# A change to a kernel

A Trainium2 kernel in raw Bass. Each change is traced through the code before it is run; then its result is given, and at the end why.

## The inputs

From the reference program:

~~~python
kernel_name = 'mk_flamingo_gated_d4_seqx_r4_c39a11'
~~~

The reference program's inputs, by name, type and shape:

~~~text
x: float32 [2, 1024, 256]
ctx_1024: float32 [2, 77, 256]
g_xattn: float32 [4]
g_ffn: float32 [4]
L0_ffn_w_gate: float32 [704, 256]
L0_ffn_w_up: float32 [704, 256]
L0_ffn_w_down: float32 [256, 704]
L1_xattn_Wq: float32 [256, 256]
L1_xattn_bq: float32 [256]
L1_xattn_Wk: float32 [256, 256]
L1_xattn_bk: float32 [256]
L1_xattn_Wv: float32 [256, 256]
L1_xattn_bv: float32 [256]
L1_xattn_We: float32 [256, 256]
L1_xattn_be: float32 [256]
L1_ffn_W1: float32 [256, 1024]
L1_ffn_b1: float32 [1024]
L1_ffn_W2: float32 [1024, 256]
L1_ffn_b2: float32 [256]
L2_xattn_ln_gamma: float32 [256]
L2_xattn_ln_beta: float32 [256]
L2_xattn_w_q: float32 [256, 1024]
L2_xattn_w_kv: float32 [256, 2048]
L2_xattn_w_out: float32 [1024, 256]
L2_xattn_b_out: float32 [256]
L2_xattn_gate: float32 [1]
L2_ffn_kernel: float32 [256, 256]
L2_ffn_bias: float32 [256]
L2_ffn_a: float32 [256, 16]
L2_ffn_b: float32 [16, 256]
L3_xattn_Wq: float32 [256, 256]
L3_xattn_bq: float32 [256]
L3_xattn_Wk: float32 [256, 256]
L3_xattn_bk: float32 [256]
L3_xattn_Wv: float32 [256, 256]
L3_xattn_bv: float32 [256]
L3_xattn_Wo: float32 [256, 256]
L3_xattn_bo: float32 [256]
L3_ffn_gate_w: float32 [16, 256]
L3_ffn_w_gate: float32 [16, 256, 128]
L3_ffn_w_up: float32 [16, 256, 128]
L3_ffn_w_down: float32 [16, 128, 256]
L3_ffn_sw_gate: float32 [256, 128]
L3_ffn_sw_up: float32 [256, 128]
L3_ffn_sw_down: float32 [128, 256]
~~~

## The kernel

This version passes the check below. Parts that the changes do not touch are left out, as marked.

~~~python
from contextlib import ExitStack
import concourse.bass as bass
from concourse import mybir
from concourse.alu_op_type import AluOpType as ALU
F32 = mybir.dt.float32
F32R = mybir.dt.float32r
BF16 = mybir.dt.bfloat16
I32 = mybir.dt.int32
ACT = mybir.ActivationFunctionType
AX_X = mybir.AxisListType.X
AX_XY = mybir.AxisListType.XY
RMAX = bass.bass_isa.ReduceOp.max
P = 128
D = 256
KD = D // P
B, S = 2, 1024
T = B * S // P
TB = T // B
SK = 77
H = 16
HK = H * SK
KT = -(-HK // P)
# ... lines 23 to 27 left out
NM1 = 1024 // P
NE = 16
EH = 128
LAST_SPLIT = 10
G = 4
GT = T // G
# ... lines 34 to 40 left out
class Count:
    def __init__(self, sem=None):
        self.sem, self.base, self.k, self.odd = sem, 0, 0, 0
# ... lines 44 to 60 left out
def has(t):
    return not isinstance(t, int) or 0 <= t < T
def wait(eng, sem, value):
    if not (isinstance(value, int) and value <= 0):
        eng.wait_ge(sem, value)
def pipeline(eng, first, step, counts=(), last=T):
# ... lines 67 to 71 left out
    looped(eng, counts, (T - 6) // 2, pair)
    for s in range(T - 2, last + 1):
        step(s, s % 2)
def flamingo(nc, x_in, ctx_t, ctx_r, gates, tables, attn_in, bias_rows, fp4_in, ffn1_in, ffn2_in, moe_in,
             v_pairs, out):
    with ExitStack() as stack:
# ... lines 78 to 80 left out
        def sem(name):
            return enter(nc.semaphore(name))
        x = sb("x", [P, T * D])
# ... lines 84 to 86 left out
        pmask = sb("pmask", [P, KT, 3])
# ... lines 88 to 95 left out
        b1c = sb("b1c", [P, NM1])
# ... lines 97 to 110 left out
        work, work_at = region("work", 8960)
# ... lines 112 to 129 left out
        A, crow, Vb, Wo = {}, {}, {}, {}
        at = [0]
        A[2] = carve(zone2, at, (KD, B * HK))
        crow[2] = carve(zone2, at, (B * HK,), BF16, 96)
        wo_at = at[0]
        Wo[2] = carve(zone2, at, (8, D))
        Vb[2] = carve(zone2, at, (B * KT * 3 * VW[2],))
# ... lines 137 to 139 left out
        A[3] = carve(zone13, at, (KD, B * HK))
        for l in (1, 3):
            crow[l] = carve(zone13, at, (B * HK,), BF16, 96)
            Vb[l] = carve(zone13, at, (B * KT * 3 * VW[l],))
            Wo[l] = carve(zone13, at, (2, D))
        zone13_used = at[0]
        at = [0]
        A[1] = carve(early, at, (KD, B * HK))
# ... lines 148 to 153 left out
        W2 = carve(early, at, (NM1, D))
        w12_raw = early[:, FP4_END:FP4_END + 4096]
        w12_lo = rounded("w12_lo", early_at, FP4_END, [P, 4096])
        w12_hi = rounded("w12_hi", early_at, KD * B * HK, [P, 4096])
        a2_raw = zone2[:, 0:KD * B * HK]
        a2_lo = rounded("a2_lo", zone2_at, 0, [P, KD * B * HK])
        a2_hi = rounded("a2_hi", early_at, 0, [P, KD * B * HK])
        a3_raw = zone13[:, 0:KD * B * HK]
        a3_lo = rounded("a3_lo", zone13_at, 0, [P, KD * B * HK])
        a3_hi = rounded("a3_hi", zone2_at, 0, [P, KD * B * HK])
        a1_raw = early[:, 0:KD * B * HK]
        a1_lo = rounded("a1_lo", early_at, 0, [P, KD * B * HK])
        A1_HI_AT = 5888
        a1_hi = (rounded("a1_hi0", work_at, A1_HI_AT, [P, B * HK]),
                 rounded("a1_hi1", early_at, KD * B * HK, [P, B * HK]))
        A_PARTS = {1: ([(a1_hi[0], 0), (a1_hi[1], 0)], [(a1_lo, k * B * HK) for k in range(KD)]),
                   2: tuple([(a, k * B * HK) for k in range(KD)] for a in (a2_hi, a2_lo)),
                   3: tuple([(a, k * B * HK) for k in range(KD)] for a in (a3_hi, a3_lo))}
        wo_raw = zone2[:, wo_at:wo_at + 8 * D]
        wo_lo = rounded("wo_lo", zone2_at, wo_at, [P, 8 * D])
        at = [KD * B * HK]
# ... lines 175 to 182 left out
        x_hi = rounded("x_hi", zone13_at, 0, [P, KD, T * P])
        x_lo = rounded("x_lo", zone13_at, KD * T * P, [P, KD, T * P])
        bank = [enter(nc.psum_tensor(f"bank{n}", [P, 512], F32)) for n in range(8)]
        ld = {n: sem(f"ld_{n}") for n in ("x", "const", "ctx", "gate", "bias", "a2", "a3", "a1", "fp4_gate", "fp4_up", "fp4_down", "gate_w", "w1",
                                          "ffn2", "moe", "sel", "vout3", "vout1", "vout2", "vin3", "vin1", "vin2")}
        stage_done = sem("stage_done")
        NENG = 5
        nstage = {}
        def end_stage(eng, name):
            eng.drain().then_inc(stage_done, 1)
            nstage[name] = nstage.get(name, 0) + 1
            eng.wait_ge(stage_done, NENG * nstage[name])
        vector_waits_taken = sem("vector_waits_taken")
        tensor_waits_taken = sem("tensor_waits_taken")
        pool_waits_taken = sem("pool_waits_taken")
        w_hi_done = sem("w_hi_done")
        w_lo_done = sem("w_lo_done")
        HI_BEFORE = {"A1": 0, "W12": 4, "A2": 4 + 16, "Wo": 20 + T, "A3": 24 + T, "experts": 24 + 2 * T}
        LO_BEFORE = {w: n - 2 for w, n in HI_BEFORE.items()}
        a1_lo_by_vector = sem("a1_lo_by_vector")
        chain = sem("vector_chain")
        chain_n = Count(chain)
        pool_chain = sem("pool_chain")
        def link(dve, instruction):
            instruction.then_inc(chain, 1)
            dve.wait_ge(chain, chain_n.up())
        def settle(eng, taken=vector_waits_taken):
            eng.sem_inc(taken, 1)
        def stage_sems(name, *names):
            return {n: sem(f"{name}_{n}") for n in names}
        FRONT = ("stat_ready", "rstd_ready", "xn_ready", "tr_filled", "tr_copied")
        set_s = stage_sems("setup", "dve_filled", "dve_read", "act_filled", "act_read", "hi_done", "kb_ready",
                           "vp_zero", "vb_ready")
        q_s = stage_sems("fp4w", "m_ready", "pool_ready", "vector_ready", "misc", "amax", "gw",
                         "tanh", "bias_hi")
        a_s = {l: stage_sems(f"att{l}", *FRONT, "s_ready", "s_read", "exp_done", "y_ready", "y_read",
                             *(("o_ready", "on_ready", "hi_done") if l else ())) for l in range(4)}
        f_s = {0: stage_sems("ffn0", *FRONT, "gu_ready", "silu_done", "h_done", "m_ready", "hq_ready",
# ... lines 221 to 228 left out
        def ln_stats(dve, t, slot, s, twice=False):
            link(dve, dve.bn_stats(st[:, slot, :], xt(t)))
            settle(dve)
            link(dve, dve.bn_aggr(mv[:, slot, :], st[:, slot, :]))
            mul, add = (1.0 + EPS, EPS * EPS) if twice else (1.0, EPS)
            dve.tensor_scalar(ve[:, slot:slot + 1], mv[:, slot, 1:2], mul, add, ALU.mult,
                              ALU.add).then_inc(s["stat_ready"], 1)
        def ln_root(pool, t, slot, s):
            wait(pool, s["stat_ready"], t + 1)
            pool.tensor_tensor(rstd[:, slot:slot + 1], ve[:, slot:slot + 1], mhalf[:, 0:1],
                               ALU.pow).then_inc(s["rstd_ready"], 1)
        def ln_apply(dve, t, slot, s, dst):
# ... lines 241 to 246 stand in the diff
            at = 0
            for src, rows in blocks:
                n = src.shape[0]
                last = pe.transpose(dst[0:rows, at:at + n], src, ident[0:n, 0:n])
                at += n
            last.then_inc(s["tr_filled"], 1)
            tr.up()
        def take(act, s, tr, dst, rows, cols, banks, shape=None):
            src = bank[banks[tr.odd]][0:rows, 0:cols]
            if shape:
                src = src.rearrange("p (a b) -> p a b", a=shape)
            act.wait_ge(s["tr_filled"], tr.up())
            act.copy(dst, src).then_inc(s["tr_copied"], 1)
        at = [0]
        xn = [carve(work, at, (D,)) for _ in range(2)]
        xnT = [carve(work, at, (KD, P)) for _ in range(2)]
        common = at[0]
        prob = [carve(work, at, (KT * P,)) for _ in range(2)]
        probT = carve(work, at, (KT, P))
        onorm = carve(work, at, (1024,))
        onormT = carve(work, [at[0] - 3 * D], (2, P))
        assert at[0] <= A1_HI_AT and A1_HI_AT + B * HK <= 8960 - 2 * D
# ... lines 269 to 293 left out
        parts = carve(work, at, (T * P,), BF16, 96)
# ... lines 295 to 302 left out
        def setup_layout():
            got = {l: {} for l in (1, 2, 3)}
            def put(l, names, slab, at):
                for name in names:
                    n = H * WIDTH[l] // P
                    shape, rows = {"WqT": ((n, D), P), "Wq": ((KD, 1024), P), "Wk": ((KD, n * P), P),
# ... lines 309 to 311 left out
                                   "vp": ((B * KT, WIDTH[l]), P)}[name]
# ... lines 313 to 339 left out
        before, total = {}, 0
# ... lines 341 to 499 left out
        def setup_pool(pool, l):
            b, e, nt, hpt = setup_buffers(l)
            pool.wait_ge(ld[f"vin{l}"], 16 * 4)
            vb = Vb[l].rearrange("p (b t s e) -> p b t s e", b=B, t=KT, s=3)
            for bb in range(B):
                for j in range(3):
                    pool.tensor_tensor(vb[:, bb, :, j, 0:e], b["vp"][:, bb * KT:(bb + 1) * KT, :],
                                       pmask[:, :, j:j + 1].to_broadcast([P, KT, e]), ALU.mult)
# ... lines 508 to 510 left out
        def setup_sync(sp, l):
# ... lines 512 to 514 left out
            for bb in range(B):
                sp.dma_start(v_pairs[l][bb * HK:(bb + 1) * HK, :].rearrange("(h k) e -> k h e", h=H),
                             b["v"][:, bb, :].rearrange("k (h e) -> k h e", h=H)).then_inc(ld[f"vout{l}"], 16)
            sp.wait_ge(ld[f"vout{l}"], 32)
            full = HK // P
            for bb in range(B):
                sp.dma_start(b["vp"][:, bb * KT:bb * KT + full, :],
                             v_pairs[l][bb * HK:bb * HK + full * P, :].rearrange("(t p) e -> p t e", p=P)
                             ).then_inc(ld[f"vin{l}"], 16)
                sp.dma_start(b["vp"][0:HK - full * P, bb * KT + full, :],
                             v_pairs[l][bb * HK + full * P:(bb + 1) * HK, :]).then_inc(ld[f"vin{l}"], 16)
        def load_attention(sp, l):
            b, e, nt, hpt = setup_buffers(l)
            src = attn_in[l]
            for name, ap in src.items():
                if name == "n":
                    continue
                dst = Wo[l] if name == "Wo" else b[name]
                sp.dma_start(dst, ap).then_inc(ld[f"a{l}"], 16)
        def fp4_scale(dve, src, sc, inv, apply=True):
# ... lines 535 to 565 left out
        def quantise_vector(dve, pieces):
            s = q_s
            for n in pieces:
# ... lines 569 to 702 left out
        def expert_place(e):
            return e + NE + 1 - LAST_SPLIT if not isinstance(e, int) or e < LAST_SPLIT else e - LAST_SPLIT
        def weight_parts(w, n):
            if w == "A1":
                at, c = n % 2 * B * HK + n // 2 * HK, n // 2 * HK
                return a1_raw[:, at:at + HK], a1_hi[n % 2][:, c:c + HK], a1_lo[:, at:at + HK]
            if w == "W12" and n % 2 == 0:
                return tuple(a[:, 0:2048].rearrange("p (a b) -> p a b", a=KD)[:, :, n // 2 * P:(n // 2 + 1) * P]
                             for a in (w12_raw, w12_hi, w12_lo))
            if w == "W12":
                at, width = 2048 + n // 2 * D, D
            elif w == "experts":
                at, width = expert_place(n) * EW, EW
            else:
                width = 8 * D // 4 if w == "Wo" else KD * B * HK // T
                at = n * width
            return tuple(a[:, bass.ds(at, width)] for a in
                         {"W12": (w12_raw, w12_hi, w12_lo), "A2": (a2_raw, a2_hi, a2_lo),
                          "A3": (a3_raw, a3_hi, a3_lo), "Wo": (wo_raw, wo_hi, wo_lo),
                          "experts": (ew_raw, ew_hi, ew_lo)}[w])
# ... lines 723 to 731 left out
        def att0_tensor(pe):
            s, tr = a_s[0], Count()
            def step(t, p):
# ... lines 735 to 745 left out
                if has(t + 1):
                    pe.wait_ge(s["xn_ready"], t + 2)
                    transposes(pe, s, tr, [(xn[1 - p][:, k * P:(k + 1) * P], P) for k in range(KD)], TR34)
# ... lines 749 to 756 left out
        def att0_scalar(act):
            s, tr = a_s[0], Count()
            def step(t, p):
                if has(t - 1):
                    take(act, s, tr, probT[0:SK, 0, :], SK, P, TR34)
                if has(t + 1):
                    take(act, s, tr, xnT[1 - p], P, D, TR34, KD)
                if has(t):
                    act.wait_ge(s["s_read"], t + 1)
                    act.activation(prob[p][:, 0:SK], bank[p][:, 0:SK], ACT.Exp,
                                   bias=small[:, p:p + 1]).then_inc(s["exp_done"], 1)
            pipeline(act, -1, step, [(tr, 4)])
            end_stage(act, "act")
# ... lines 770 to 775 stand in the diff
                                      negate=True).then_inc(s["s_read"], 1)
                if has(t + 1):
                    ln_apply(dve, t + 1, 1 - p, s, xn[1 - p]).then_inc(s["xn_ready"], 1)
                if has(t + 2):
                    ln_stats(dve, t + 2, p, s)
                if has(t - 1):
                    y = bank[6 + p]
                    dve.wait_ge(s["y_ready"], t)
                    link(dve, dve.reciprocal(small[:, 2:3], y[:, D:D + 1]))
                    link(dve, dve.tensor_tensor(small[:, 3:4], small[:, 2:3], tg[:, 0:1], ALU.mult))
                    dve.scalar_tensor_tensor(xt(t - 1), y[:, 0:D], small[:, 3:4], xt(t - 1), ALU.mult,
# ... lines 787 to 796 stand in the diff
                split_pool(pool, w, n)
            with pool.Fori(first, T // 2) as i:
                for p in range(2):
                    ln_root(pool, 2 * i + p, p, s)
                if behind:
                    for p in range(2):
# ... lines 803 to 808 stand in the diff
        def value_items(l):
            return [(g, k, max(tile_heads(k)[0], h0), min(tile_heads(k)[1], h1 - 1))
                    for g, (h0, h1) in enumerate(OUT_BANKS[l]) for k in range(KT)
                    if max(tile_heads(k)[0], h0) <= min(tile_heads(k)[1], h1 - 1)]
        def att_tensor(pe, l):
            s, tr = a_s[l], Count()
            no, nt, vw = len(OUT_BANKS[l]), H * WIDTH[l] // P, VW[l]
            on_units, row = max(1, nt // 4), {1: 0, 2: 2, 3: 4}[l]
            def scores(t, p, j):
                h0, h1 = SCORE_BANKS[j]
                wait(pe, s["s_read"], 3 * t - 2 + j)
                n, col = (h1 - h0) * SK, (t // TB) * HK + h0 * SK
# ... lines 821 to 826 left out
            def project(t, unit):
                pe.wait_ge(s["tr_copied"], unit)
                wait(pe, s["y_read"], t - 2)
                for k in range(nt):
                    for i, (o, w) in enumerate(three((onT_hi, onT_lo), (wo_hi, wo_lo)) if l == 2 else ((onormT, Wo[l]),)):
# ... lines 832 to 835 left out
            def values(t, p, units):
                v0 = ((t - 1) // TB) * KT * 3 * vw
# ... lines 838 to 852 left out
            def step(t, p):
                if l == 1 and isinstance(t, int) and t in (0, 3):
                    pe.wait_ge(*((a1_lo_by_vector, 2) if t == 0 else (w_lo_done, 2)))
                if has(t):
                    pe.wait_ge(s["tr_copied"], tr.n)
                    scores(t, p, 0)
                if has(t - 2):
                    for u in range(on_units):
                        n = min(4, nt)
                        pe.wait_ge(s["on_ready"], no * (t - 2) + (1 if no == 1 else 2 + u))
                        transposes(pe, s, tr, [(onorm[:, k * P:(k + 1) * P], P) for k in range(n * u, n * u + n)], TR34)
                    on_unit = tr.n
                units = []
                for j in range(3):
                    if has(t) and j < 2:
                        scores(t, p, j + 1)
                    if has(t - 1):
                        if j == 0:
                            pe.wait_ge(s["exp_done"], t)
                        transposes(pe, s, tr, [(prob[1 - p][:, k * P:(k + 1) * P], P) for k in range(*PT_CHUNKS[j])],
                                   TR34)
                        units.append(tr.n)
                if has(t + 1):
                    pe.wait_ge(s["xn_ready"], t + 2)
                    transposes(pe, s, tr, [(xn[1 - p][:, k * P:(k + 1) * P], P) for k in range(KD)], TR34)
                if l == 2 and isinstance(t, int) and t == 2:
                    pe.wait_ge(w_lo_done, LO_BEFORE["Wo"] + 4)
                if has(t - 2):
                    project(t, on_unit)
                if has(t - 1):
                    values(t, p, units)
            pipeline(pe, -1, step, [(tr, 2 * (4 + on_units))], T + 1)
            end_stage(pe, "pe")
        def att_scalar(act, l):
            s, tr = a_s[l], Count()
            on_units = max(1, H * WIDTH[l] // P // 4)
            def take_high(dst, n):
                src = bank[TR34[tr.odd]][:, 0:n * P].rearrange("p (a b) -> p a b", a=n)
                act.wait_ge(s["tr_filled"], tr.up())
                act.copy(dst, src).then_inc(s["hi_done"], 1)
            def step(t, p):
                if l == 1 and isinstance(t, int) and t == -1:
                    for n in range(2):
                        split_scalar(act, "A1", n)
# ... lines 897 to 908 left out
                if isinstance(t, int) and t == -1:
                    for w, n in {1: [("A1", 2), ("A1", 3)], 2: [("Wo", n) for n in range(4)], 3: []}[l]:
                        split_scalar(act, w, n)
                if has(t):
                    act.wait_ge(s["s_read"], 3 * t + 3)
                    act.activation(prob[p][:, 0:HK], prob[p][:, 0:HK], ACT.Exp).then_inc(s["exp_done"], 1)
                if l == 3 and (not isinstance(t, int) or 4 <= t < 14):
                    split_scalar(act, "experts", t - 4)
            if l == 3:
                act.wait_ge(ld["moe"], 16)
            pipeline(act, -1, step, [(tr, 2 * (4 + on_units))], T + 1)
            end_stage(act, "act")
        def att_vector(dve, l):
            s, tr, his = a_s[l], Count(), Count()
# ... lines 923 to 927 left out
                src = bank[TR34[tr.odd]][:, 0:n * P].rearrange("p (a b) -> p a b", a=n)
                tr.up()
                dve.wait_ge(s["hi_done"], his.up())
                dve.tensor_tensor(dst, src, hi.bitcast(F32), ALU.subtract).then_inc(s["tr_copied"], 1)
            def step(t, p):
                def shift(j):
                    h0, h1 = SCORE_BANKS[j]
                    n = h1 - h0
                    sc = bank[j][:, 0:n * SK].rearrange("p (h k) -> p h k", h=n)
                    dve.wait_ge(s["s_ready"], 3 * t + j + 1)
                    link(dve, dve.tensor_reduce(mx[:, h0:h1], sc, AX_X, ALU.max))
# ... lines 939 to 944 stand in the diff
                    tr.up()
                elif has(t - 2):
                    for u in range(on_units):
                        take_low(onT_lo[:, 4 * u:4 * u + 4, :], onT_hi[:, 4 * u:4 * u + 4, :], 4)
                for j in range(3 if has(t - 1) else 0):
# ... lines 950 to 960 stand in the diff
                        raw, hi, lo = weight_parts("A1", n)
                        dve.wait_ge(w_hi_done, n + 1)
                        dve.tensor_tensor(lo, raw, hi.bitcast(F32), ALU.subtract).then_inc(a1_lo_by_vector, 1)
                if has(t + 1):
                    take_low(xT_lo[1 - p][:], xT_hi[1 - p][:], KD)
                if has(t - 2):
                    dve.wait_ge(s["y_ready"], t - 1)
                    dve.scalar_tensor_tensor(xt(t - 2), bank[7][:, 0:D], gate, xt(t - 2), ALU.mult,
                                             ALU.add).then_inc(s["y_read"], 1)
                if has(t - 1):
                    for g, (h0, h1) in enumerate(OUT_BANKS[l]):
# ... lines 972 to 978 left out
            pipeline(dve, -2, step, [(tr, 2 * (4 + on_units)), (his, 6 if l == 2 else 2), (chain_n, 2 * (3 + 2 + no))], T + 1)
# ... lines 980 to 982 left out
        def ffn0_tensor(pe):
            s, tr = f_s[0], Count()
            def step(t, p):
# ... lines 986 to 1011 left out
                if has(t + 1):
                    pe.wait_ge(s["xn_ready"], t + 2)
                    transposes(pe, s, tr, [(xq[1 - p][:, k * P:(k + 1) * P], P) for k in range(KD)], TR45)
            pipeline(pe, -1, step, [(tr, 6)], T + 1)
            end_stage(pe, "pe")
        def ffn0_scalar(act):
            s, tr = f_s[0], Count()
# ... lines 1019 to 1022 left out
                if has(t):
                    wait(act, s["h_done"], t)
                    act.wait_ge(s["gu_ready"], 2 * t + 1)
                    for c in range(2):
                        last = act.activation(sg[:, c, :], bank[c][:, 0:HALF], ACT.Silu)
                    last.then_inc(s["silu_done"], 1)
                if has(t + 1):
                    take(act, s, tr, xnT[1 - p], P, D, TR45, KD)
            pipeline(act, -1, step, [(tr, 6)], T + 1)
            end_stage(act, "act")
        NH, NX = FI // QB, D // QB
        def ffn0_vector(dve):
# ... lines 1035 to 1040 stand in the diff
                    fp4_scale(dve, xn[q], sc, inv)
                    link(dve, fp4_steps(dve, xn[q], xm[q], inv))
                    link(dve, dve.tensor_tensor(xn[q], xn[q], xm[q], ALU.add))
                    link(dve, dve.tensor_tensor(xn[q], xn[q], xm[q], ALU.subtract))
                    dve.tensor_tensor(xq[q].rearrange("p (a b) -> p a b", b=QB),
                                      xn[q].rearrange("p (a b) -> p a b", b=QB),
                                      sc[:, :, None].to_broadcast([P, NX, QB]), ALU.mult).then_inc(s["xn_ready"], 1)
                if has(t):
                    dve.wait_ge(s["silu_done"], t + 1)
                    dve.wait_ge(s["gu_ready"], 2 * t + 2)
                    wait(dve, s["hq_ready"], t - 1)
                    for c in range(2):
                        ins = dve.tensor_tensor(hy[p][:, c * HALF:(c + 1) * HALF], bank[2 + c][:, 0:HALF],
                                                sg[:, c, :], ALU.mult)
                        if c == 1:
                            ins.then_inc(s["h_done"], 1)
                    dve.wait_ge(s["h_done"], t + 1)
# ... lines 1058 to 1064 stand in the diff
                    dve.scalar_tensor_tensor(xt(t - 2), bank[6 + p][:, 0:D], tg[:, 4:5], xt(t - 2), ALU.mult,
                                             ALU.add).then_inc(s["y_read"], 1)
            pipeline(dve, -2, step, [(chain_n, 2 * (1 + 8 + 5 + 2))], T + 1)
            end_stage(dve, "dve")
        def ffn0_pool(pool):
            s = f_s[0]
            pc = Count(pool_chain)
            pc.base = 1 + 2 * len(POOL_PIECES)
            def plink(ins):
                ins.then_inc(pool_chain, 1)
                pool.wait_ge(pool_chain, pc.up())
            def finish(y, m, dst, sc, n):
                plink(pool.tensor_tensor(y, y, m, ALU.add))
                plink(pool.tensor_tensor(y, y, m, ALU.subtract))
                return pool.tensor_tensor(dst.rearrange("p (a b) -> p a b", b=QB),
                                          y.rearrange("p (a b) -> p a b", b=QB),
                                          sc[:, :, None].to_broadcast([P, n, QB]), ALU.mult)
# ... lines 1082 to 1093 stand in the diff
            pe.wait_ge(s["xn_ready"], t + 1)
            wait(pe, s["tr_copied"], tr.n)
            for k in range(KD):
                last = pe.transpose(bank[5][:, k * P:(k + 1) * P], xn[j % 2][:, k * P:(k + 1) * P], ident[:])
            last.then_inc(s["tr_filled"], 1)
            tr.up()
        def group_front_vector(dve, s, j, t0):
            if j < GT:
                ln_stats(dve, t0 + j, j, s)
# ... lines 1103 to 1111 stand in the diff
                    extra(t // GT)
            with pool.Fori(2, G) as g:
                for j in range(GT):
                    ln_root(pool, g * GT + j, j, s)
                if extra:
                    extra(g)
# ... lines 1118 to 1123 stand in the diff
            for j in range(GT):
                group_transposes(pe, s, tr, j, j)
            def up(g, at, m, first=False):
                if first:
                    pe.wait_ge(w_lo_done, LO_BEFORE["W12"] + 2 * m + 1)
                wait(pe, s["relu_done"], NM1 * g + m - 1)
                passes = [(w, a, k) for w, a in ((w12_hi, xg_hi), (w12_hi, xg_lo), (w12_lo, xg_hi))
                          for k in range(KD)]
                for n, (w, a, k) in enumerate(passes):
                    last = pe.matmul(bank[m % 2][:], w[:, k * 1024 + m * P:k * 1024 + (m + 1) * P],
                                     a[:, k, bass.ds(at, 512)], start=n == 0, stop=n == len(passes) - 1)
                last.then_inc(s["h_ready"], 1)
            def down(g, m, first=False):
                if first:
                    pe.wait_ge(w_lo_done, LO_BEFORE["W12"] + 2 * m + 2)
                pe.wait_ge(s["lo_done"], NM1 * g + m + 1)
# ... lines 1140 to 1148 left out
                if m == NM1 - 1:
# ... lines 1150 to 1153 left out
            def group(g, at, front, first=False):
                pe.wait_ge(s["tr_copied"], tr.n)
                for m in range(NM1):
# ... lines 1157 to 1159 left out
                    elif not first:
                        down(g - 1, NM1 - 2 + m)
# ... lines 1162 to 1164 left out
            pe.wait_ge(w_lo_done, LO_BEFORE["W12"] + 2 * NM1)
            looped(pe, [(tr, GT)], G - 2, lambda i: group(i + 1, i * -512 + 512, True))
            group(G - 1, (G - 1) % 2 * 512, False)
            down(G - 1, NM1 - 2)
            down(G - 1, NM1 - 1)
            end_stage(pe, "pe")
        def ffn1_scalar(act):
            s, tr = f_s[1], Count()
            def take_tile(at, j):
                act.wait_ge(s["tr_filled"], tr.up())
                act.copy(xg_hi[:, :, bass.ds(at + j * P, P)], bank[5][:, 0:D].rearrange("p (a b) -> p a b", a=KD)
                         ).then_inc(s["x_hi_done"], 1)
            def unit(g, m):
                n = NM1 * g + m + 1
# ... lines 1179 to 1184 left out
            def group(g, next_at, front, pieces=()):
                for m in range(NM1):
# ... lines 1187 to 1189 left out
                    for n in pieces[m:m + 1]:
                        split_scalar(act, "A2", n)
            act.wait_ge(ld["w1"], 32)
            for n in range(NM1):
                split_scalar(act, "W12", n)
            for j in range(GT):
                take_tile(0, j)
            for n in range(NM1, 2 * NM1):
                split_scalar(act, "W12", n)
            group(0, 512, True, range(NM1))
            looped(act, [(tr, GT)], G - 2, lambda i: group(i + 1, i * 512, True))
            group(G - 1, None, False, range(NM1, 2 * NM1))
            end_stage(act, "act")
# ... lines 1203 to 1209 stand in the diff
                    cols = bass.ds(at + j * P, P)
                    dve.wait_ge(s["x_hi_done"], g1 * GT + j + 1)
                    dve.tensor_tensor(xg_lo[:, :, cols], bank[5][:, 0:D].rearrange("p (a b) -> p a b", a=KD),
                                      xg_hi[:, :, cols].bitcast(F32), ALU.subtract).then_inc(s["tr_copied"], 1)
            def residual(g):
                dve.wait_ge(s["y_ready"], g + 1)
                for j in range(GT):
                    t = g * GT + j
                    dve.scalar_tensor_tensor(xt(t), bank[6 + j // 2][:, (j % 2) * D:(j % 2 + 1) * D], tg[:, 5:6],
                                             xt(t), ALU.mult, ALU.add).then_inc(s["y_read"], 1)
            def group(g, next_at, front, first=False):
                for m in range(NM1):
                    if front:
                        side(g + 1, next_at, m)
                    dve.wait_ge(s["hi_done"], NM1 * g + m + 1)
                    dve.tensor_tensor(r_lo[m % 2][:], rf[m % 2], r_hi[m % 2][:].bitcast(F32),
                                      ALU.subtract).then_inc(s["lo_done"], 1)
                    if m == 1 and not first:
                        residual(g - 1)
            for m in range(NM1):
                side(0, 0, m)
# ... lines 1231 to 1236 stand in the diff
            s, tr = f_s[2], Count()
            def step(t, p):
                if has(t + 1):
                    pe.wait_ge(s["xn_ready"], t + 2)
                    transposes(pe, s, tr, [(xn[1 - p][:, k * P:(k + 1) * P], P) for k in range(KD)], TR34)
                if has(t):
                    pe.wait_ge(s["tr_copied"], tr.n - 1 if has(t + 1) else tr.n)
                    wait(pe, s["y_read"], t - 1)
                    for k in range(KD):
                        pe.matmul(bank[6 + p][:, 0:D], xnT[p][:, k, :], W2f[:, k, :], start=k == 0, stop=False)
                    pe.matmul(bank[6 + p][:, 0:D], ones3[:], brow[:, 3 * D:4 * D], start=False,
                              stop=True).then_inc(s["y_ready"], 1)
            pipeline(pe, -1, step, [(tr, 2)])
            end_stage(pe, "pe")
        def ffn2_scalar(act):
            s, tr = f_s[2], Count()
            def step(t, p):
                if has(t + 1):
                    wait(act, s["y_ready"], t)
                    take(act, s, tr, xnT[1 - p], P, D, TR34, KD)
                if has(t):
                    split_scalar(act, "A3", t)
            pipeline(act, -1, step, [(tr, 2)])
            end_stage(act, "act")
# ... lines 1261 to 1270 stand in the diff
                    dve.scalar_tensor_tensor(xt(t - 1), bank[7 - p][:, 0:D], tg[:, 6:7], xt(t - 1), ALU.mult,
                                             ALU.add).then_inc(s["y_read"], 1)
            pipeline(dve, -2, step, [(chain_n, 4)])
            end_stage(dve, "dve")
        NU = NE + 1
        XT_AT, LG_AT, BT_AT, Z_AT, SIG_AT, TOP_AT, CT_AT, SPLIT_AT = range(2, 6), 7, 9, 10, 10, 11, 13, 14
        def prev_unit(g, e):
            return NU * g + e + 1 - (1 if e == 0 else 3 if e == 1 else 2)
        def slot(e):
            return 2 if e == NE else e % 2
        def weights(part, e, which, k=0):
            at = expert_place(e) * EW + which * KD * EH
            return part[:, at:at + D] if which == 2 else part[:, at + k * EH:at + (k + 1) * EH]
        def moe_tensor(pe):
            s, tr = f_s[3], Count()
            def side(g1, e):
                if e in XT_AT:
                    group_transposes(pe, s, tr, g1 * GT + e - 2, e - 2)
                if e == LG_AT:
                    pe.wait_ge(s["tr_copied"], tr.n)
                    cols = bass.ds(g1 * 512, 512)
# ... lines 1292 to 1295 left out
                    last.then_inc(s["tr_filled"], 1)
                    tr.up()
                if e == BT_AT:
# ... lines 1299 to 1303 left out
                    last.then_inc(s["tr_filled"], 1)
                    tr.up()
                if e == CT_AT:
                    pe.wait_ge(s["comb_ready"], g1 + 1)
# ... lines 1308 to 1310 left out
                    last.then_inc(s["tr_filled"], 1)
                    tr.up()
            def gate_up(g, e):
                if isinstance(g, int) and g == 0 and e >= LAST_SPLIT:
                    pe.wait_ge(w_lo_done, LO_BEFORE["experts"] + e + 1)
# ... lines 1316 to 1364 left out
        def moe_scalar(act):
            s, tr = f_s[3], Count()
            def side(g1, e):
                if e in XT_AT:
                    t = g1 * GT + e - 2
                    act.wait_ge(s["tr_filled"], tr.up())
                    act.copy(x_hi[:, :, bass.ds(t * P, P)], bank[5][:, 0:D].rearrange("p (a b) -> p a b", a=KD)
                             ).then_inc(s["x_hi_done"], 1)
                if e == LG_AT:
                    act.wait_ge(s["tr_filled"], tr.up())
                    act.copy(lgT, bank[5][0:NE, :]).then_inc(s["tr_copied"], 1)
                if e == BT_AT:
                    act.wait_ge(s["tr_filled"], tr.up())
                    act.copy(lg, bank[5][:, 0:GT * NE].rearrange("p (a b) -> p a b", a=GT)
                             ).then_inc(s["tr_copied"], 1)
                if e == SIG_AT:
                    act.wait_ge(s["z_ready"], g1 + 1)
                    act.activation(lg, lg, ACT.Sigmoid).then_inc(s["sig_done"], 1)
                if e == CT_AT:
                    act.wait_ge(s["tr_filled"], tr.up())
# ... lines 1385 to 1392 left out
            def group(g, front, first=False):
                for e in range(NU):
# ... lines 1395 to 1397 left out
                    if first and e < NU - LAST_SPLIT:
                        split_scalar(act, "experts", LAST_SPLIT + e)
# ... lines 1400 to 1402 left out
            looped(act, [(tr, 7)], G - 2, lambda i: group(i + 1, True))
            group(G - 1, False)
            end_stage(act, "act")
        def moe_vector(dve):
            s = f_s[3]
            dve.memset(comb, 0.0)
            link(dve, dve.tensor_copy(gw_hi[:], gwT[:]))
            dve.tensor_tensor(gw_lo[:], gwT[:], gw_hi[:].bitcast(F32), ALU.subtract).then_inc(s["gw_ready"], 1)
            def side(g1, e):
                if e - 1 in XT_AT:
                    t = g1 * GT + e - 3
                    cols = bass.ds(t * P, P)
# ... lines 1415 to 1421 stand in the diff
                    link(dve, dve.scalar_tensor_tensor(n2, mv[:, :, 1], float(D), rstd[:], ALU.mult, ALU.mult))
                    link(dve, dve.tensor_tensor(n2, n2, rstd[:], ALU.mult))
                    dve.tensor_scalar(n2, n2, 1e-24, None, ALU.max).then_inc(s["n2_ready"], 1)
                if e == Z_AT:
                    dve.wait_ge(s["rn_ready"], g1 + 1)
                    dve.wait_ge(s["tr_copied"], 7 * g1 + 6)
                    dve.tensor_tensor(lg, lg, small[:, 4:8, None].to_broadcast([P, GT, NE]),
                                      ALU.mult).then_inc(s["z_ready"], 1)
                if e == TOP_AT:
                    dve.wait_ge(s["sig_done"], g1 + 1)
                    settle(dve)
                    for j in range(GT):
# ... lines 1434 to 1447 left out
                if e == SPLIT_AT:
                    dve.wait_ge(s["tr_copied"], 7 * g1 + 7)
                    dst = parts[:, bass.ds(g1 * 512, 512)]
                    two, one = (parts[0:n, bass.ds(g1 * 512, 512)] for n in (64, 32))
# ... lines 1452 to 1456 left out
            def unit(g, e, between):
# ... lines 1458 to 1467 left out
                between()
# ... lines 1469 to 1489 left out
        def moe_pool_extra(pool):
            s = f_s[3]
            def extra(g):
                wait(pool, s["n2_ready"], g + 1)
                pool.tensor_tensor(small[:, 4:8], small[:, 0:4], mhalf[:], ALU.pow).then_inc(s["rn_ready"], 1)
            return extra
# ... lines 1496 to 1498 left out
        def _(sp):
# ... lines 1500 to 1536 left out
            sp.dma_start(out.rearrange("(t p) d -> p t d", p=P),
                         x[:].rearrange("p (t d) -> p t d", t=T)).then_inc(ld["x"], 16)
# ... lines 1539 to 1582 left out
        def _(dve):
# ... lines 1584 to 1587 left out
            setup_vector(dve, "kv", 1)
            quantise_vector(dve, (4, 5))
            setup_vector(dve, "bias", 1)
            misc_vector(dve)
            dve.wait_ge(ld["x"], 16)
            att0_vector(dve)
            ffn0_vector(dve)
            att_vector(dve, 1)
            ffn1_vector(dve)
            att_vector(dve, 2)
            ffn2_vector(dve)
            att_vector(dve, 3)
            moe_vector(dve)
        def zero_pads(pool):
            for q in prob:
                pool.memset(q[:, HK:KT * P], 0.0)
        @block.gpsimd
        def _(pool):
            pool.memset(mhalf[:], -0.5)
            pool.memset(ones3[:], 0.0).then_inc(pool_chain, 1)
            pool.wait_ge(pool_chain, 1)
            for r in range(3):
                pool.memset(ones3[32 * r:32 * r + 1, :], 1.0)
            pool.dma_start(sel[:], tables["sel"]).then_inc(ld["sel"], 16)
            for l in (3, 1, 2):
                pool.memset(scratch[l]["vp"][64:128], 0.0).then_inc(set_s["vp_zero"], 1)
            pool.wait_ge(ld["const"], 16 * NCONST)
# ... lines 1615 to 1629 stand in the diff
    import numpy as np
    import concourse.bacc as bacc
    from concourse.bass_utils import run_bass_kernel_spmd
    i = {k: np.asarray(v) for k, v in inputs.items()}
    nc = bacc.Bacc("TRN2", target_bir_lowering=False, num_devices=1)
    arrays = {}
    def dram(name, a):
        a = np.ascontiguousarray(a)
        arrays[f"in_{name}"] = a
        return nc.dram_tensor(f"in_{name}", a.shape, mybir.dt.from_np(a.dtype), kind="ExternalInput").ap()
    def by_partition(w):
        return w.reshape(-1, P, w.shape[-1]).transpose(1, 0, 2)
    ctx = i["ctx_1024"]
    ctx_t = dram("ctx_t", by_partition(ctx.reshape(B * SK, D).T))
# ... lines 1644 to 1646 left out
    pair = np.arange(KT * P).reshape(KT, P)
    first = np.array([tile_heads(t)[0] for t in range(KT)])
    slot = pair // SK - first[:, None]
    pmask = ((slot[:, :, None] == np.arange(3)) & (pair[:, :, None] < HK)).transpose(1, 0, 2)
# ... lines 1651 to 1662 left out
    def columns(v):
        return v.reshape(-1, P).T
    def attention(l, wq, wk, wv, wo, **more):
        got = {"WqT": dram(f"WqT{l}", by_partition(wq.T)), "Wk": dram(f"Wk{l}", by_partition(wk)),
               "Wv": dram(f"Wv{l}", by_partition(wv)), "Wo": dram(f"Wo{l}", by_partition(wo))}
# ... lines 1668 to 1673 left out
    attn_in = {
# ... lines 1675 to 1679 left out
        3: attention(3, i["L3_xattn_Wq"].T, i["L3_xattn_Wk"].T, i["L3_xattn_Wv"].T, i["L3_xattn_Wo"].T,
# ... lines 1681 to 1691 left out
    ffn2_in = [dram("k_in", by_partition(i["L2_ffn_kernel"])), dram("a_in", i["L2_ffn_a"].T),
# ... lines 1693 to 1697 left out
    experts = np.concatenate([experts_up(i["L3_ffn_w_gate"], i["L3_ffn_sw_gate"]),
                              experts_up(i["L3_ffn_w_up"], i["L3_ffn_sw_up"]), down], axis=2)
    experts = np.roll(experts, NE + 1 - LAST_SPLIT, axis=1)
    moe_in = [dram("gate_w_in", i["L3_ffn_gate_w"]), dram("experts_in", experts.reshape(P, -1))]
    x_in = dram("x_in", i["x"].reshape(B * S, D))
    v_pairs = {l: nc.dram_tensor(f"v_pairs{l}", (B * HK, e), F32, kind="Internal").ap()
# ... lines 1704 to 1709 left out
~~~

## The check

Each version is built for the chip and then run in the instruction-level simulator with its race detector on. The run must end, and the outputs must be finite and agree with the reference within bounds. A version can fail by a data race, a semaphore race, a deadlock, NaN or inf, wrong values, a read of memory that it has not written, or a refusal by the build. The simulator fills memory that was never written with NaN and refuses most reads of bytes that still belong to an earlier tile. The race detector takes semaphore waits and drains, with what follows from them, as order. Queue order serves between TensorE's matmuls and transposes, except in the row-tile case below; on another engine it does not order a compute instruction's write after an earlier compute instruction's read, whatever the distance. It also counts as data races, when nothing orders them, two engines on one PSUM bank and 32-partition quadrant, reads included; two matmuls from different row tiles of one tiling mode into one bank and quadrant; and two Pool instructions in which different Q7 cores both read or both write the same 16 partitions, the cores being counted from each operand's start partition. A wait on an engine's compute instruction covers its earlier compute instructions. Most reads of SBUF or PSUM bytes last written under another tensor's name are refused, padding included.

## Change 1, to the kernel above

~~~diff
--- before.py
+++ after.py
@@ -241,6 +241,16 @@
             wait(dve, s["rstd_ready"], t + 1)
             return dve.tensor_scalar(dst, xt(t), mv[:, slot, 0:1], rstd[:, slot:slot + 1], ALU.subtract,
                                      ALU.mult)
+        def lead_vector(dve, s, twice=False, apply=True):
+            for t in range(2):
+                ln_stats(dve, t, t, s, twice)
+            if apply:
+                ln_apply(dve, 0, 0, s, xn[0]).then_inc(s["xn_ready"], 1)
+        def lead_pool(pool, s):
+            for t in range(2):
+                ln_root(pool, t, t, s)
+        def led(t):
+            return isinstance(t, int) and t < 2
         def transposes(pe, s, tr, blocks, banks):
             wait(pe, s["tr_copied"], tr.n - 1)
             dst = bank[banks[tr.odd]]
@@ -770,6 +780,8 @@
         def att0_vector(dve):
             s = a_s[0]
             def step(t, p):
+                if isinstance(t, int) and t == T:
+                    lead_vector(dve, f_s[0], apply=False)
                 if has(t):
                     dve.wait_ge(s["s_ready"], t + 1)
                     dve.tensor_reduce(small[:, p:p + 1], bank[p][:, 0:SK], AX_X, ALU.max,
@@ -787,10 +799,11 @@
                                              ALU.add).then_inc(s["y_read"], 1)
             pipeline(dve, -2, step, [(chain_n, 8)])
             end_stage(dve, "dve")
-        def roots_pool(pool, s, behind=None, start=0, pieces=0, between=()):
+        def roots_pool(pool, s, then, behind=None, start=0, pieces=0, between=()):
             first = 2 if between else start // 2 + 1 if behind else 0
             for t in range(2 * first):
-                ln_root(pool, t, t % 2, s)
+                if not led(t):
+                    ln_root(pool, t, t % 2, s)
                 for w, n in between[t - 1:t] if t else ():
                     split_pool(pool, w, n)
             for w, n in between[2 * first - 1:] if between else ():
@@ -803,6 +816,7 @@
                         split_pool(pool, behind, 2 * i + p - start - 2)
             for n in range(T - start - 2, pieces) if behind else ():
                 split_pool(pool, behind, n)
+            lead_pool(pool, then)
             end_stage(pool, "pool")
         def three(a, b):
             return (a[0], b[0]), (a[0], b[1]), (a[1], b[0])
@@ -939,6 +953,8 @@
                     dve.tensor_tensor(prob[p][:, h0 * SK:h1 * SK].rearrange("p (h k) -> p h k", h=n), sc,
                                       mx[:, h0:h1, None].to_broadcast([P, n, SK]),
                                       ALU.subtract).then_inc(s["s_read"], 1)
+                if isinstance(t, int) and t == T + 1:
+                    lead_vector(dve, f_s[l])
                 if has(t):
                     shift(0)
                 if has(t - 2) and l != 2:
@@ -950,11 +966,11 @@
                     tr.up()
                 if has(t):
                     shift(1)
-                if has(t + 1):
+                if has(t + 1) and not led(t + 2):
                     ln_apply(dve, t + 1, 1 - p, s, xn[1 - p]).then_inc(s["xn_ready"], 1)
                 if has(t):
                     shift(2)
-                if has(t + 2):
+                if has(t + 2) and not led(t + 2):
                     ln_stats(dve, t + 2, p, s, twice=l == 2)
                 if l == 1 and isinstance(t, int) and t == -1:
                     for n in range(2):
@@ -1035,6 +1051,8 @@
             s = f_s[0]
             def step(t, p):
                 q = 1 - p
+                if isinstance(t, int) and t == T + 1:
+                    lead_vector(dve, a_s[1])
                 if has(t + 1):
                     link(dve, ln_apply(dve, t + 1, q, s, xn[q]))
                     sc, inv = qsc[q][:, 48:48 + NX], qinv[:, 48:48 + NX]
@@ -1058,7 +1076,7 @@
                     sc, inv = qsc[p][:, 0:NH], qinv[:, 0:NH]
                     fp4_scale(dve, hy[p], sc, inv)
                     fp4_steps(dve, hy[p], hm[p], inv).then_inc(s["m_ready"], 1)
-                if has(t + 2):
+                if has(t + 2) and not led(t + 2):
                     ln_stats(dve, t + 2, p, s)
                 if has(t - 2):
                     dve.wait_ge(s["y_ready"], t - 1)
@@ -1082,12 +1100,13 @@
             plink(pool.memset(hq[0][:, FI:FP], 0.0))
             plink(pool.memset(hq[1][:, FI:FP], 0.0))
             def step(t, p):
-                if has(t + 2):
+                if has(t + 2) and not led(t + 2):
                     ln_root(pool, t + 2, p, s)
                 if has(t):
                     pool.wait_ge(s["m_ready"], t + 1)
                     finish(hy[p], hm[p], hq[p][:, 0:FI], qsc[p][:, 0:NH], NH).then_inc(s["hq_ready"], 1)
             pipeline(pool, -2, step, [(pc, 4)])
+            lead_pool(pool, a_s[1])
             end_stage(pool, "pool")
         TR5 = (5, 5)
         def group_transposes(pe, s, tr, t, j):
@@ -1103,9 +1122,10 @@
             if j > 0:
                 t = t0 + j - 1
                 ln_apply(dve, t, j - 1, s, xn[(j - 1) % 2]).then_inc(s["xn_ready"], 1)
-        def roots_groups(pool, s, behind, extra=None):
+        def roots_groups(pool, s, behind, extra=None, then=None):
             for t in range(2 * GT):
-                ln_root(pool, t, t % GT, s)
+                if not led(t):
+                    ln_root(pool, t, t % GT, s)
                 for w, n in behind.get(t, ()):
                     split_pool(pool, w, n)
                 if extra and t % GT == GT - 1:
@@ -1118,6 +1138,8 @@
             if not extra:
                 for n in range(T):
                     split_pool(pool, "A2", n)
+            if then:
+                lead_pool(pool, then)
             end_stage(pool, "pool")
         def ffn1_tensor(pe):
             s, tr = f_s[1], Count()
@@ -1203,7 +1225,7 @@
         def ffn1_vector(dve):
             s = f_s[1]
             def side(g1, at, m):
-                if m <= GT:
+                if m <= GT and not (isinstance(g1, int) and g1 == 0 and m < 2):
                     group_front_vector(dve, s, m, g1 * GT)
                 if 2 <= m < GT + 2:
                     j = m - 2
@@ -1231,6 +1253,7 @@
             group(0, 512, True, True)
             looped(dve, [(chain_n, 2 * GT)], G - 2, lambda i: group(i + 1, i * 512, True))
             group(G - 1, None, False)
+            lead_vector(dve, a_s[2], True)
             residual(G - 1)
             end_stage(dve, "dve")
         def ffn2_tensor(pe):
@@ -1261,10 +1284,13 @@
         def ffn2_vector(dve):
             s = f_s[2]
             def step(t, p):
-                if has(t + 1):
+                if isinstance(t, int) and t == T:
+                    dve.wait_ge(s["tr_filled"], T)
+                    lead_vector(dve, a_s[3])
+                if has(t + 1) and not led(t + 2):
                     wait(dve, s["tr_filled"], t)
                     ln_apply(dve, t + 1, 1 - p, s, xn[1 - p]).then_inc(s["xn_ready"], 1)
-                if has(t + 2):
+                if has(t + 2) and not led(t + 2):
                     ln_stats(dve, t + 2, p, s)
                 if has(t - 1):
                     dve.wait_ge(s["y_ready"], t)
@@ -1415,7 +1441,7 @@
                     dve.wait_ge(s["x_hi_done"], t + 1)
                     dve.tensor_tensor(x_lo[:, :, cols], bank[5][:, 0:D].rearrange("p (a b) -> p a b", a=KD),
                                       x_hi[:, :, cols].bitcast(F32), ALU.subtract).then_inc(s["tr_copied"], 1)
-                if e <= GT:
+                if e <= GT and not (isinstance(g1, int) and g1 == 0 and e < 2):
                     group_front_vector(dve, s, e, g1 * GT)
                 if e == GT + 1:
                     n2 = small[:, 0:GT]
@@ -1615,15 +1641,16 @@
             setup_pool(pool, 3)
             setup_pool(pool, 2)
             misc_pool(pool)
-            roots_pool(pool, a_s[0])
+            roots_pool(pool, a_s[0], f_s[0])
             ffn0_pool(pool)
             zero_pads(pool)
-            roots_pool(pool, a_s[1], between=[("A1", 2), ("A1", 3)])
-            roots_groups(pool, f_s[1], {t: [("W12", 2 * t), ("W12", 2 * t + 1)] for t in range(NM1)})
+            roots_pool(pool, a_s[1], f_s[1], between=[("A1", 2), ("A1", 3)])
+            roots_groups(pool, f_s[1], {t: [("W12", 2 * t), ("W12", 2 * t + 1)] for t in range(NM1)},
+                         then=a_s[2])
             zero_pads(pool)
-            roots_pool(pool, a_s[2], between=[("Wo", n) for n in range(4)])
-            roots_pool(pool, f_s[2], "A3", 0, T)
-            roots_pool(pool, a_s[3], "experts", 4, LAST_SPLIT)
+            roots_pool(pool, a_s[2], f_s[2], between=[("Wo", n) for n in range(4)])
+            roots_pool(pool, f_s[2], a_s[3], "A3", 0, T)
+            roots_pool(pool, a_s[3], f_s[3], "experts", 4, LAST_SPLIT)
             roots_groups(pool, f_s[3], {2 * GT - 1: [("experts", n) for n in range(LAST_SPLIT, NE + 1)]},
                          moe_pool_extra(pool))
 def kernel(**inputs):
~~~

### Trace

1. Hunks in order.
 - Adds `lead_vector` (stats of tiles 0 and 1, then optionally tile 0 into `xn[0]`), `lead_pool` (two roots) and `led`. They touch st, mv, ve and rstd slots 0 and 1.
 - att0_vector: lead for `f_s[0]` at t==T, without apply.
 - roots_pool: new argument `then`, skips roots 0 and 1 of its unrolled part, and calls lead_pool before end_stage.
 - att_vector: lead for `f_s[l]` at T+1; skips tile 0's apply and the stats of tiles 0 and 1.
 - ffn0_vector and ffn0_pool: lead for `a_s[1]`; skip stats and roots 0 and 1.
 - roots_groups: skips roots 0 and 1, optional `then`.
 - ffn1_vector: side(0) skips m<2; lead for `a_s[2]`, twice=True, before the last residual.
 - ffn2_vector: waits tr_filled T, then leads `a_s[3]`; skips.
 - moe side: skips e<2 in group 0.
 - Call sites of the pool functions.

2. Are stats, roots and applies each produced exactly once per phase?
 - att0 keeps its own stats. Its `roots_pool(pool, a_s[0], f_s[0])` has no behind or between, so first=0 and the Fori covers tiles 0 and 1; the `led` skip never runs.
 - ffn0: the lead gives stats 0 and 1. Steps -2 and -1 skip by `not led(t + 2)`, in vector and pool alike. Tile 0's apply stays at step -1, matching apply=False.
 - att1 and att2: first=2, so roots 0 and 1 fall in the unrolled range and are skipped. ffn2: first=0//2+1=1. att3: first=4//2+1=3. No loop repeats roots 0 or 1.
 - att apply: at t=-1, t+2=1 is led, so tile 0 is skipped; at t=0, t+2=2, so tile 1 is applied. xn_ready then reads 1 from the lead, 2 from step 0.
 - ffn1 and moe: j=0 did stats(0); j=1 did stats(1) and apply(0). Both are skipped. j=2 does stats(2, slot 2) and apply(1). The counts agree.

3. Destination slots: att at t=-1 has p=1, so the old code wrote `xn[1 - p]`=xn[0] from slot 0. ffn1 wrote `xn[(j - 1) % 2]`=xn[0], slot 0. The lead uses `ln_apply(dve, 0, 0, s, xn[0])`, the same. Only attention 2 used `twice=l == 2`, and only its lead passes True.

4. Is x final for tiles 0 and 1 when the lead reads it? att0 adds tile t-1 at step t, so tiles 0 and 1 are done by step 2, and the lead is at step 16. att and ffn0 add tile t-2, finished by step 3, lead at 17. ffn2: by step 2, lead at 16. In ffn1 the lead runs before `residual(G - 1)`, which covers tiles 12 to 15 only; residual(0) ran in group 1 at m==1. Many `link` waits on the DVE chain lie between, and a wait on an engine's compute instruction covers its earlier compute instructions. The reads are ordered.

5. Could the lead overwrite mv or ve while they are still needed? The last applies of slots 0 and 1 (tiles 14 and 15, or 12 and 13 in ffn1) did `wait(dve, s["rstd_ready"], t + 1)`, so Pool has finished reading ve. The apply's read of mv precedes the lead's bn_stats on DVE, and `link` waits for that bn_stats before bn_aggr writes mv. st is rewritten after its former bn_aggr was linked.

6. rstd: Pool writes slot 0 after `stat_ready` of the next phase reaches 1. That increment sits on a DVE instruction issued after the last apply, so the apply's read is covered. Next phase: stats(2) reuse ve slot 0 after DVE waited rstd_ready 1, inside the lead, or in ffn0's step -1 apply. In ffn1, stats(4) belong to group 1, after apply(0) long before. Nothing is left unordered.

7. xn[0] against PE readers.
 - att: the last even tile, 14, is transposed at PE step 13. DVE's `take_low(xT_lo[1 - p][:], ...)` at step 13 waits hi_done, which ScalarE raises after tr_filled of that unit. The lead at 17 follows.
 - ffn1: tile 14 (j=2) is covered by `dve.wait_ge(s["x_hi_done"], g1 * GT + j + 1)` in group 2's side for g1=3.
 - ffn2: no such copy on DVE, so is there a gap? `dve.wait_ge(s["tr_filled"], T)` requires 16 transposed tiles; one increment per tile, so tile 14 is done.
 - ffn0: PE transposes xq, not xn. DVE's own reads of xn[0] for tile 14 lie at step 13, with links after.

8. Does xn[0] survive until the next phase reads it? After each lead, the old phase's remaining DVE work is residuals and, in attention 2, `take_low` into `onT_lo`. xn is carved at the start of `work` and is live at steady state beside every phase's buffers, so an alias would already break those phases. At the next phase's start, `zero_pads` writes prob, carved after `common`, and a1_hi0 sits at 5888. The carve lines of some phase buffers are left out; what is printed shows no overlap and the name stays the same.

9. Deadlock: lead_vector with apply waits for Pool, whose lead_pool stands behind its weight splits. Does some split wait on DVE work behind the lead?
 - ffn1: Pool needs A2 pieces through 15; ScalarE makes 8 to 15 in group G-1, which needs only DVE's group G-1 hi/lo work and residual(G-2), both before the lead.
 - ffn2: Pool needs A3 piece 15, ScalarE step 15. Its step 14 take waits y_ready 14, which PE reaches with y_read 12 or 13, given by DVE by step 14. The lead is at 16.
 - att3: experts 0 to 9 are split by ScalarE through t=13, before DVE 17.
 - att1 and att2: splits are done in the prologue.
 - ffn0: Pool's step 16 is empty of waits, and its step 15 needs m_ready 16 from DVE step 15.
 No cycle appears. In att0 the lead does not wait for Pool at all.

10. Semaphores: stat_ready and rstd_ready are separate per phase, one incrementing engine each, values rising 1, 2. Raising them before end_stage meets no earlier waiter at a lower count. Chain counts: leads run only in unrolled integer steps or after `looped`, so the per-trip totals stay right; each removed link is outside a loop too. Each ln_stats keeps its `settle`.

11. Loop variables: `led` and every `t == T` test check isinstance int, so symbolic trips take the ordinary path. side in ffn1 and moe tests `isinstance(g1, int) and g1 == 0`; group(0) passes g1=1.

12. Operand legality: the lead reuses existing instructions with two-slot indices inside four-slot tiles. Pool's pow acts on SBUF [P,1] operands, as before.

13. Weighing: no fault emerges. The riskiest new access is the early write of xn[0] in ffn2, closed by `dve.wait_ge(s["tr_filled"], T)`; elsewhere hi_done and x_hi_done close it. The version should pass, with remaining doubt on left-out buffer layouts.

Verdict before the run: it passes the check (chance of passing: 88 in 100).

### Result

The version failed with a data race.

~~~text
RaceCondition: Single-core race (core 0)
READ(work) without proper synchronization with prior op WRITE(work) which is Pool instruction #136, but this READ is only synchronized with Pool instructions through #135.
Prior Instruction I-11464 :  PL Memset wait:S[stage_done]>=15 out=[dt.float32@work_set+2256:[[8960, 128], [1, 48]]] mode=Const constant=0 
Current Instruction I-1032 :  PE Matmult out=[dt.float32@bank3_set+128:[[512, 128], [1, 128]]] in=[dt.float32@ident_set:[[128, 128], [1, 128]], dt.float32@work_set+2176:[[8960, 128], [1, 128]]] start_tensor_calc=True stop_tensor_calc=True is_transpose=True tile_size=(128, 128) tile_position=(0, 0)  update:S[att1_tr_filled]++1
~~~

## Trying a fix

The message sets PE's transpose (att1_tr_filled), reading work 2176 to 2303, against Pool's memset of 48 columns from 2256. `prob[0]` starts at 1024 (two xn and two xnT, 256 each) and HK is 1232, so 2256 is its first pad column: the memset comes from `zero_pads`. Before, roots 0 and 1 followed `zero_pads`, so rstd_ready, then xn_ready, carried the memset to PE. Change 1's `lead_pool(pool, a_s[1])` raises both before `end_stage`, hence before `zero_pads`. PE transposes tile 0's prob in step 1, before waiting for xn_ready 3. Attention 2 has the same slip through `then=a_s[2]`; attention 3 has no `zero_pads`. Zeroing before `end_stage` could hit live ffn buffers, likely sharing those bytes. A semaphore on both memsets, awaited by PE, keeps the lead.

~~~diff
--- before.py
+++ after.py
@@ -198,4 +198,5 @@
         w_hi_done = sem("w_hi_done")
         w_lo_done = sem("w_lo_done")
+        pads_zeroed = sem("pads_zeroed")
         HI_BEFORE = {"A1": 0, "W12": 4, "A2": 4 + 16, "Wo": 20 + T, "A3": 24 + T, "experts": 24 + 2 * T}
         LO_BEFORE = {w: n - 2 for w, n in HI_BEFORE.items()}
@@ -896,4 +897,6 @@
                 if has(t - 1):
                     values(t, p, units)
+            if l < 3:
+                pe.wait_ge(pads_zeroed, 2 * l)
             pipeline(pe, -1, step, [(tr, 2 * (4 + on_units))], T + 1)
             end_stage(pe, "pe")
@@ -1627,5 +1630,5 @@
         def zero_pads(pool):
             for q in prob:
-                pool.memset(q[:, HK:KT * P], 0.0)
+                pool.memset(q[:, HK:KT * P], 0.0).then_inc(pads_zeroed, 1)
         @block.gpsimd
         def _(pool):
~~~

Each `zero_pads` adds 2, so attention 1 waits for 2 and attention 2 for 4, before any prob transpose. Increments 3 and 4 lie behind stage barriers that follow PE's first wait, so no semaphore race arises. Pool reaches the memsets straight after its barrier without needing PE, so no deadlock. One semaphore more should fit. The remaining risk is a later fault hidden by this one, resting on left-out buffers. Chance of passing: 82 in 100.

The patched version passed the check.

The run bears out that the order was missing, and the diff shows that the patched version keeps the lead; it was not run on a chip. The patch cures the fault. PE's wait stands before `pipeline`, so it also orders PE's first transposes and scores after the memsets, which the fault itself does not require. The wait for attention 2 was not tested alone. The phrase "raises both" above is inexact: `lead_pool` raises `rstd_ready`; `xn_ready` comes from DVE's `lead_vector`.

## Why change 1 failed

The check's rule decides: a wait on an engine's compute instruction covers its earlier compute instructions, and none that comes later. The moved roots used to cover the memsets. At PE step 1, `exp_done` 1 now leads back to roots 0 and 1 and to no later root.

The Trainium skill's architecture page says engines synchronise only through semaphores and calls unsynced access a real hazard, so a chip lacks the order too. Whether a stale pad would change the output was not run.

The trace in hindsight. Step 8 met the fault's place and passed it by: "`zero_pads` writes prob, carved after `common`". It asked only whether the memset overlaps `xn`, and never who reads the pad or what orders that read.

Step 2 counted stats, roots and applies, and its counts hold, but it did not ask what else a moved root's signal had ordered. The printed code showed it: in the failing version `zero_pads(pool)` carries no increment, and it sits between `ffn0_pool(pool)` and `roots_pool(pool, a_s[1], ...)`.

Step 13 therefore weighed the wrong risk: the early `xn[0]` write in ffn2 was indeed closed, while the unmoved memset had lost its order.

To carry over. When a signalling instruction is moved ahead of other work of its engine, list the reads and writes there that it used to follow and now precedes. For each conflicting access on another engine that must come after them, find a wait that still covers them.
